# A change to a kernel

A Trainium2 kernel in raw Bass. Each change is traced through the code before it is run; then its result is given, and at the end why.

## The inputs

From the reference program:

~~~python
kernel_name = 'mk_adaln_d2_jaxref_r8_4f40ed'
~~~

The reference program's inputs, by name, type and shape:

~~~text
L0_attn_x: float32 [16, 512, 128]
L0_attn_w_attn: float32 [128, 384]
L0_attn_w_proj: float32 [128, 128]
L0_ffn_W_r: float32 [128, 128]
L0_ffn_W_k: float32 [128, 128]
L0_ffn_W_v: float32 [128, 128]
L0_ffn_mu_r: float32 [128]
L0_ffn_mu_k: float32 [128]
L0_c: float32 [16, 128]
L0_wmod: float32 [128, 768]
L1_attn_Wq: float32 [128, 128]
L1_attn_Wk: float32 [128, 128]
L1_attn_Wv: float32 [128, 128]
L1_attn_Wg: float32 [128, 128]
L1_attn_Wo: float32 [128, 128]
L1_attn_gn_w: float32 [128]
L1_attn_gn_b: float32 [128]
L1_ffn_Wqkv: float32 [384, 128]
L1_ffn_bqkv: float32 [384]
L1_ffn_Wo: float32 [128, 128]
L1_ffn_bo: float32 [128]
L1_ffn_g1: float32 [128]
L1_ffn_be1: float32 [128]
L1_ffn_g2: float32 [128]
L1_ffn_be2: float32 [128]
L1_ffn_Wg: float32 [8, 128]
L1_ffn_W1: float32 [8, 128, 512]
L1_ffn_b1: float32 [8, 512]
L1_ffn_W2: float32 [8, 512, 128]
L1_ffn_b2: float32 [8, 128]
L1_c: float32 [16, 128]
L1_wmod: float32 [128, 768]
~~~

## The kernel

This version passes the check below. Parts that the changes do not touch are left out, as marked.

~~~python
from contextlib import ExitStack
import concourse.bass as bass
from concourse import mybir
F32 = mybir.dt.float32
I32 = mybir.dt.int32
U32 = mybir.dt.uint32
ALU = mybir.AluOpType
ACT = mybir.ActivationFunctionType
AX = mybir.AxisListType
B, T, C = 16, 512, 128
P = 128
TPB = T // P
NT = B * TPB
H, D = 16, 8
# ... lines 15 to 26 left out
def wait(e, sem, value):
    if isinstance(value, int) and value <= 0:
        return
    e.wait_ge(sem, value)
def prologue(nc, A, K):
    with ExitStack() as ctx:
        sb = lambda n, s, d=F32: ctx.enter_context(nc.sbuf_tensor(n, s, d))
        sem = lambda n: ctx.enter_context(nc.semaphore(n))
# ... lines 35 to 60 left out
        def diagonals(e, g, done):
            if g >= 2:
                e.wait_ge(wg_ps, g - 1)
            e.tensor_tensor(diag[:, g % 2, :, :], K.ident[:, :].unsqueeze(1).to_broadcast([P, 4, P]),
                            gates[:, g // 4, 4 * (g % 4):4 * (g % 4) + 4].unsqueeze(2).to_broadcast([P, 4, P]),
                            ALU.mult).then_inc(done, 1)
        with nc.Block() as block:
            @block.sync
            def _(sp):
# ... lines 70 to 74 left out
                for g in range(4):
                    sp.dma_start(K.X[:, 16 * g:16 * g + 16, :],
# ... lines 77 to 85 left out
                sp.dma_start(K.blk[:, :, :], A["k_blk"].rearrange("p (h j) -> p h j", h=H)).then_inc(s_tab, 16)
# ... lines 87 to 90 left out
                sp.dma_start(bo_row[:, :], row(A["L1_ffn_bo"]).to_broadcast([P, P])).then_inc(s_v, 16)
# ... lines 92 to 153 left out
            def _(v):
# ... lines 155 to 159 left out
                def clamp(out, x, tmp):
                    link(v.scalar_tensor_tensor(out=tmp[0], in0=x, scalar=-1.0, in1=x, op0=ALU.mult, op1=ALU.max))
                    link(v.tensor_scalar(tmp[1], x, 0.0, 2.0, ALU.is_ge, ALU.mult))
                    link(v.tensor_scalar(tmp[0], tmp[0], GATE_MIN, None, ALU.max))
                    link(v.scalar_tensor_tensor(out=out, in0=tmp[1], scalar=-1.0, in1=tmp[0],
                                                op0=ALU.add, op1=ALU.mult))
                def x_stats(n):
                    if n % 16 == 0:
                        v.wait_ge(K.x_in[n // 16], 16)
                    tile_stats(v, K, K.X, n, stats)
# ... lines 170 to 172 left out
                v.tensor_copy(sc_rep[:, :, :], sc[:, 16:32].unsqueeze(1).to_broadcast([P, 8, 16])).then_inc(crep, 1)
# ... lines 174 to 177 left out
                for k in (CA0, CB0, CA1):
                    link(v.tensor_scalar(K.mod[:, k, :], K.mod[:, k, :], 1.0, None, ALU.add))
# ... lines 180 to 185 left out
                v.tensor_copy(bv_rep[:, :], K.cols[:, BV:BV + 1].to_broadcast([P, P])).then_inc(vrep, 1)
                v.wait_ge(tab_ps, 1)
                link(v.tensor_copy(K.tab[:, 0, :], ps[0][:, 0:P]))
                link(v.tensor_scalar(K.tab[:, 1, :], ps[0][:, P:2 * P], 1.0, None, ALU.add))
# ... lines 190 to 192 left out
                link(v.tensor_tensor(K.bo[:, :], ps[5][:, P:2 * P], bo_row[:, :], ALU.add))
def finish_stats_vector(v, K, var_ready, std_ready, rstd_ready, part=0, n=slice(0, NT)):
    mean0, m20, mean1, m21 = (K.bn[:, n, i] for i in (1, 2, 4, 5))
    v.tensor_tensor(K.diff[:, n], mean0, mean1, ALU.subtract).then_inc(var_ready, 1)
    v.tensor_tensor(K.var[:, n], m20, m21, ALU.add).then_inc(var_ready, 1)
    v.wait_ge(var_ready, 5 * part + 2)
    v.scalar_tensor_tensor(out=K.std[:, n], in0=K.diff[:, n], scalar=P / 4.0, in1=K.diff[:, n],
                           op0=ALU.mult, op1=ALU.mult).then_inc(var_ready, 1)
    v.wait_ge(var_ready, 5 * part + 3)
    v.tensor_tensor(K.var[:, n], K.var[:, n], K.std[:, n], ALU.add).then_inc(var_ready, 1)
    v.tensor_tensor(K.diff[:, n], mean0, mean1, ALU.add).then_inc(var_ready, 1)
    v.wait_ge(std_ready, part + 1)
    v.reciprocal(K.rstd[:, n], K.std[:, n]).then_inc(rstd_ready, 1)
    v.wait_ge(rstd_ready, 2 * part + 1)
    v.wait_ge(var_ready, 5 * part + 5)
    v.scalar_tensor_tensor(out=K.nmr[:, n], in0=K.diff[:, n], scalar=-0.5, in1=K.rstd[:, n],
                           op0=ALU.mult, op1=ALU.mult).then_inc(rstd_ready, 1)
def finish_stats_scalar(act, K, var_ready, std_ready, rstd_ready, part=0, n=slice(0, NT)):
    act.wait_ge(var_ready, 5 * part + 4)
    act.activation(K.std[:, n], K.var[:, n], ACT.Sqrt, bias=K.eps[:, 0:1], scale=1.0 / P).then_inc(std_ready, 1)
    act.wait_ge(rstd_ready, 2 * part + 2)
def tile_stats(v, K, x, n, done):
    v.bn_stats(K.bn[:, ds(n, 1), :].rearrange("p a f -> p (a f)"), x[:, ds(n, 1), :].rearrange("p a f -> p (a f)"))\
     .then_inc(done, 1)
def attention(nc, A, K, layer):
# ... lines 218 to 225 stand in the diff
        sem = lambda n: ctx.enter_context(nc.semaphore(f"a{layer}_{n}"))
        pb = lambda n: ctx.enter_context(nc.psum_tensor(f"a{layer}_{n}", [P, 512], F32))
        pS = [pb(f"pS{c}") for c in range(3)]
        pR, pT, pQ, pI, pO = pb("pR"), pb("pT"), pb("pQ"), pb("pI"), pb("pO")
        xn = sb("xn", [P, TPB, P])
# ... lines 231 to 242 stand in the diff
            ea = sb("ea", [P, 2, 2 * P])
            eb = sb("eb", [P, 2, 2 * P])
            den = sb("den", [P, H])
            wqkv = K.wqkv0[:, :]
        else:
            ra = sb("ra", [P, 2, 2 * P])
            rb = sb("rb", [P, 2, 2 * P])
            gate = sb("gate", [P, 2 * T])
            sq = sb("sq", [P, P])
            vs = sb("vs", [P, H])
            sd = sb("sd", [P, H])
# ... lines 254 to 260 stand in the diff
        gate_ps, gate_ready, rope_read, rope_b = sem("gate_ps"), sem("gate_ready"), sem("rope_read"), sem("rope_b")
        kv_ready, u_done, t_done, red_done = sem("kv_ready"), sem("u_done"), sem("t_done"), sem("red_done")
        p_done, r_ready, q_T, qT_ready = sem("p_done"), sem("r_ready"), sem("q_T"), sem("qT_ready")
        inter_ps, inter_ready = sem("inter_ps"), sem("inter_ready")
        den_done, rec_done, y_ready, y_T, yT_ready = (sem("den_done"), sem("rec_done"), sem("y_ready"),
                                                      sem("y_T"), sem("yT_ready"))
        aff_done, sq_done, var_done, sd_done = sem("aff_done"), sem("sq_done"), sem("var_done"), sem("sd_done")
        proj_ps, x_done, bn_done, x_out = sem("proj_ps"), sem("x_done"), sem("bn_done"), sem("x_out")
        gw_ready, gw_out = sem("gw_ready"), sem("gw_out")
        YT = P + H * J
        yT_read = yT_ready if layer == 0 else aff_done
        qk_free = qk_ready if layer == 0 else rope_read
        def tile(t, n):
            return t[:, ds(n, 1), :].rearrange("p a f -> p (a f)")
        def column(t, n):
            return t[:, ds(n, 1)]
        def near(b, t, d):
            if isinstance(b, int) and not 0 <= 4 * b + t + d < NT:
                return None
            return b + (t + d) // 4, (t + d) % 4
        def act_normalise(act, b, t):
            wait(act, xn_T, 4 * b - 3 + t)
            act.activation(xn[:, t, :], tile(K.X, 4 * b + t), ACT.Identity, bias=column(K.nmr, 4 * b + t),
                           scale=column(K.rstd, 4 * b + t)).then_inc(xn_ready, 1)
        def pe_transpose_x(pe, b):
            for t in range(TPB):
                pe.wait_ge(xn_ready, 4 * b + t + 1)
                if t == 0:
                    wait(pe, hT_ready if layer == 0 else gate_ready, b)
                pe.transpose(pT[:, t * P:(t + 1) * P], xn[:, t, :], K.ident[:, :]).then_inc(xn_T, 1)
        def act_modulate(act, b):
            act.wait_ge(xn_T, 4 * b + 4)
            wait(act, qkv_ps, 4 * b)
            if layer == 1:
# ... lines 295 to 297 left out
        def bank_of(b, t, start):
            return (pQ, pO, pI, pR)[t] if start else pQ
# ... lines 300 to 306 left out
        def act_qkv(act, b, t, start=False):
# ... lines 308 to 310 left out
            wait(act, kv_ready, m - 3)
            if t < 3:
                wait(act, p_done, 3 * b - 3 + t + 1)
            act.activation(vv[:, t, :, 0:D], pQ[:, 2 * P:3 * P].rearrange("p (h j) -> p h j", h=H),
                           ACT.Copy).then_inc(v_ready, 1)
            if layer == 0:
# ... lines 317 to 321 left out
        def slot_free(e, b, t):
            m = 4 * b + t
            wait(e, kv_ready, m - 3)
            wait(e, t_done, 3 * (m - 3))
# ... lines 326 to 329 left out
        def vec_qk(v, b, t, start=False):
            m = 4 * b + t
            pQ = bank_of(b, t, start)
            if layer == 0:
# ... lines 334 to 336 left out
                v.scalar_tensor_tensor(out=qk[:, t, :], in0=pQ[:, 0:2 * P], scalar=1.0, in1=eb[:, t % 2, :],
                                       op0=ALU.add, op1=ALU.max).then_inc(qk_ready, 1)
            else:
                v.wait_ge(v_ready, m + 1)
                wait(v, qk_ready, m - 1)
                v.tensor_tensor(ra[:, t % 2, :], pQ[:, 0:2 * P], K.rope_c[:, t, :], ALU.mult).then_inc(rope_b, 1)
                pv = pQ[:, 0:2 * P].rearrange("p (g u i) -> p g u i", u=2, i=D // 2)
                rv = rb[:, t % 2, :].rearrange("p (g u i) -> p g u i", u=2, i=D // 2)
                sv = K.rope_s[:, t, :].rearrange("p (g u i) -> p g u i", u=2, i=D // 2)
                v.tensor_tensor(rv[:, :, 0, :], pv[:, :, 1, :], sv[:, :, 0, :], ALU.mult).then_inc(rope_b, 1)
                v.tensor_tensor(rv[:, :, 1, :], pv[:, :, 0, :], sv[:, :, 1, :], ALU.mult).then_inc(rope_read, 1)
        def pool_rope(pool, b, t):
            m = 4 * b + t
            pool.wait_ge(rope_read, m + 1)
            pool.wait_ge(rope_b, 2 * m + 2)
            slot_free(pool, b, t)
            pool.tensor_tensor(qk[:, t, :], ra[:, t % 2, :], rb[:, t % 2, :], ALU.add).then_inc(qk_ready, 1)
        def pool_kv(pool, n, t):
            pool.wait_ge(qk_ready, n + 1)
# ... lines 356 to 367 stand in the diff
                          start=True, stop=True).then_inc(u_done, 1)
        def pe_inter(pe, b, t):
            pe.wait_ge(qT_ready, 3 * b + t)
            pe.wait_ge(r_ready, 3 * b + t)
            wait(pe, yT_read, 4 * b + t - 2)
            pe.matmul(pI[:, P:P + H * J], qT[:, :], R[:, :, :].rearrange("p h j -> p (h j)"),
                      start=True, stop=True).then_inc(inter_ps, 1)
        def pe_state_sum(pe, b, t):
            wait(pe, r_ready, 3 * b + t)
            pe.wait_ge(v_ready, 4 * b + t + 1)
            pe.matmul(pR[:, 0:H * J], qk[:, t, P:2 * P], vv[:, t, :, :].rearrange("p h j -> p (h j)"),
                      start=(t == 0), stop=True, skip_group_check=True).then_inc(p_done, 1)
        def pe_transpose_q(pe, b, t):
            pe.wait_ge(qk_ready, 4 * b + t + 1)
            wait(pe, inter_ready, 3 * b + t - 1)
            pe.transpose(pI[:, 0:P], qk[:, t, 0:P], K.ident[:, :]).then_inc(q_T, 1)
        def pe_transpose_y(pe, b, t):
            m = 4 * b + t
            pe.wait_ge(y_ready, m + 1)
            if t != 2 and near(b, t, 2):
                pe.wait_ge(inter_ready, 3 * b + (2, 3, None, 4)[t])
            else:
                wait(pe, yT_read, m)
            pe.transpose(pI[:, YT:YT + P], y[:, :], K.ident[:, :]).then_inc(y_T, 1)
        def pe_project(pe, b, t):
            m = 4 * b + t
            pe.wait_ge(yT_ready, m + 1)
            wait(pe, x_done, m)
            pe.matmul(pO[:, 0:P], yT[:, :], tile(K.wgate[:, 0 if layer == 0 else 2, :, :], b),
                      start=True, stop=True).then_inc(proj_ps, 1)
        def act_inter(act, b, t):
# ... lines 399 to 405 stand in the diff
            wait(act, inter_ps, 3 * b + t - 1)
            act.activation(qT[:, :], pI[:, 0:P], ACT.Copy).then_inc(qT_ready, 1)
        def act_yT(act, b, t):
            m = 4 * b + t
            act.wait_ge(y_T, m + 1)
            if layer == 0:
                wait(act, proj_ps, m)
                act.activation(yT[:, :], pI[:, YT:YT + P], ACT.Copy).then_inc(yT_ready, 1)
            else:
                wait(act, yT_ready, m)
                act.activation(yaff[:, :], pI[:, YT:YT + P], ACT.Identity, bias=K.cols[:, GN_B:GN_B + 1],
                               scale=K.cols[:, GN_W:GN_W + 1]).then_inc(aff_done, 1)
        def pool_gate(pool, b, t, half):
            m = 4 * b + t
            pool.wait_ge(aff_done, m + 1)
            pool.wait_ge(gate_ready, b + 1)
            wait(pool, proj_ps, m)
            pool.tensor_tensor(yT[:, :], yaff[:, :], gate[:, half * T + t * P:half * T + (t + 1) * P],
                               ALU.mult).then_inc(yT_ready, 1)
        def vec_products(v, b, t):
            n = 4 * b + t
            q = qk[:, t, 0:P].rearrange("p (h i) -> p h i", h=H)
# ... lines 428 to 461 stand in the diff
            v.tensor_scalar(den[:, :], nd[:, t % 2, :, D], EPS_DEN, None, ALU.add).then_inc(den_done, 1)
        def act_square(act, b, t):
            n = 4 * b + t
            act.wait_ge(red_done, n + 1)
            wait(act, var_done, n)
            act.activation(sq[:, :], nd[:, t % 2, :, :].rearrange("p h j -> p (h j)"), ACT.Square)\
               .then_inc(sq_done, 1)
        def act_sd(act, b, t):
            n = 4 * b + t
            act.wait_ge(var_done, n + 1)
            wait(act, rec_done, n)
            act.activation(sd[:, :], vs[:, :], ACT.Sqrt, bias=K.eps[:, 0:1], scale=1.0 / D).then_inc(sd_done, 1)
        def vec_var(v, n):
            v.wait_ge(sq_done, n + 1)
            wait(v, sd_done, n)
            v.tensor_reduce(vs[:, :], sq[:, :].rearrange("p (h j) -> p h j", h=H), AX.X, ALU.add)\
             .then_inc(var_done, 1)
        def vec_rec(v, n):
# ... lines 480 to 494 stand in the diff
            wait(v, x_done, m)
            x = tile(K.X, m)
            v.tensor_tensor(x, pO[:, 0:P], x, ALU.add).then_inc(x_done, 1)
        def act_gate(act, b, half):
            act.wait_ge(gate_ps, b + 1)
            wait(act, yT_ready, 4 * (b - 1))
            act.activation(gate[:, half * T:(half + 1) * T], pT[:, :], ACT.Silu).then_inc(gate_ready, 1)
        def pe_gate(pe, b):
            pe.wait_ge(hT_ready, b + 1)
            pe.matmul(pT[:, :], K.W[:, W_G1, :], hT[:, :], start=True, stop=True).then_inc(gate_ps, 1)
        def pe_batch(pe, b, last=False):
            for t in range(TPB):
                pe_states(pe, b, t)
# ... lines 508 to 515 left out
                if not last:
                    if layer == 1 and t == 1:
# ... lines 518 to 522 left out
                if t == 3 and not last and not (isinstance(b, int) and b == B - 2):
                    pe_transpose_x(pe, b + 2)
        def act_batch(act, b, half, last=False, more=True):
            for t in range(TPB):
# ... lines 527 to 534 left out
                if layer == 1 and near(b, t, -1):
# ... lines 536 to 540 left out
                if layer == 5 and t == 3 and more:
                    act_modulate(act, b + 2)
                if layer == 1:
# ... lines 544 to 547 left out
        def vec_batch(v, b, last=False):
            for t in range(TPB):
                before, out, done = near(b, t, -1), near(b, t, -3), near(b, t, -4)
                vec_products(v, b, t)
                if before:
                    vec_sum(v, *before)
                if layer == 0:
                    if t < 3:
                        vec_state(v, b, t)
                    if before:
                        vec_den(v, 4 * before[0] + before[1], before[1])
                if not last:
                    vec_qk(v, b + 1, t)
                if before:
                    if layer == 1:
                        vec_var(v, 4 * before[0] + before[1])
                    else:
                        vec_rec(v, 4 * before[0] + before[1])
                if layer == 1 and t < 3:
                    vec_state(v, b, t)
                if out:
                    vec_residual(v, *out)
                if before:
                    if layer == 1:
                        vec_rec(v, 4 * before[0] + before[1])
                    vec_y(v, 4 * before[0] + before[1], before[1])
                if layer == 0 and done:
                    tile_stats(v, K, K.X, 4 * done[0] + done[1], bn_done)
        def pool_batch(pool, b, half, last=False):
            for t in range(TPB):
                if not (last and t == 3):
                    pool_kv(pool, 4 * b + t + 1, (t + 1) % 4)
                if layer == 1:
                    if near(b, t, -3):
# ... lines 582 to 588 stand in the diff
                pe_transpose_x(pe, 0)
                for t in range(TPB):
                    pe_qkv(pe, 0, t, start=True)
                if layer == 1:
                    pe_gate(pe, 0)
                pe_transpose_x(pe, 1)
                pe.wait_ge(v_ready, 4)
                pe.wait_ge(qk_free, 4)
                pe_batch(pe, 0)
                with pe.Fori(1, B - 2) as b:
                    pe_batch(pe, b)
                pe_batch(pe, B - 2)
                pe_batch(pe, B - 1, last=True)
# ... lines 602 to 607 left out
            def _(act):
# ... lines 609 to 617 left out
                if layer == 1:
# ... lines 619 to 626 left out
                if layer == 1:
                    act_square(act, B - 1, 3)
                act_yT(act, B - 1, 2)
                if layer == 1:
                    act_sd(act, B - 1, 3)
                act_yT(act, B - 1, 3)
            @block.vector
            def _(v):
                v.memset(vv[:, :, :, :], 1.0).then_inc(ones_set, 1)
                finish_stats_vector(v, K, var_ready, std_ready, rstd_ready)
                for t in range(TPB):
                    vec_qk(v, 0, t, start=True)
                vec_batch(v, 0)
                with v.Fori(1, B - 1) as b:
                    vec_batch(v, b)
                vec_batch(v, B - 1, last=True)
                vec_sum(v, B - 1, 3)
                if layer == 0:
                    vec_den(v, NT - 1, 3)
                else:
                    vec_var(v, NT - 1)
                vec_rec(v, NT - 1)
                vec_y(v, NT - 1, 3)
                for t in (1, 2, 3):
                    vec_residual(v, B - 1, t)
                v.wait_ge(x_done, NT)
                if layer == 0:
                    for n in range(NT - 4, NT):
                        tile_stats(v, K, K.X, n, bn_done)
            @block.gpsimd
            def _(pool):
                if layer == 1:
                    pool.tensor_tensor(K.gw[:, :], K.rows[:, 2, :], K.tab[:, 2, :], ALU.mult).then_inc(gw_ready, 1)
                    for t in range(3):
                        pool_rope(pool, 0, t)
                pool_kv(pool, 0, 0)
                pool_batch(pool, 0, 0)
                with pool.Fori(0, B // 2 - 1) as i:
                    pool_batch(pool, 2 * i + 1, 1)
                    pool_batch(pool, 2 * i + 2, 0)
                pool_batch(pool, B - 1, 1, last=True)
                if layer == 1:
# ... lines 669 to 671 left out
            def _(sp):
                if layer == 0:
                    row = lambda v: v.rearrange("(a n) -> a n", a=1)
                    sp.dma_start(K.rope_c[:, :, :], A["k_rope_c"].rearrange("(t p) n -> p t n", p=P)).then_inc(tab_in, 16)
                    sp.dma_start(K.rope_s[:, :, :], A["k_rope_s"].rearrange("(t p) n -> p t n", p=P)).then_inc(tab_in, 16)
                    sp.dma_start(K.smask[:, :], A["k_smask"]).then_inc(tab_in, 16)
                    for i, v in enumerate(("g1", "be1", "g2", "be2")):
                        sp.dma_start(K.rows[:, i, :], row(A["L1_ffn_" + v]).to_broadcast([P, P])).then_inc(tab_in, 16)
                    sp.dma_start(K.w1[:, :, 0:DF], A["L1_ffn_W1"].rearrange("e d f -> d e f")).then_inc(tab_in, 16)
                    sp.dma_start(K.w2[:, :, :, :], A["L1_ffn_W2"].rearrange("e (c p) f -> p e c f", p=P)).then_inc(tab_in, 16)
                    sp.wait_ge(tab_in, 9 * 16)
                if layer == 1:
                    sp.wait_ge(gw_ready, 1)
                    rows = A["ys"][1:1 + B * T, :].rearrange("(g n p) f -> g p n f", p=P, n=4)
                    for g in range(NT // 4):
                        sp.dma_start(rows[g][:, :, 2 * P:], K.gw[:, :].unsqueeze(1).to_broadcast([P, 4, P])).then_inc(gw_out, 16)
                    with sp.Fori(0, B) as b:
                        sp.wait_ge(x_done, 4 * b + 4)
                        sp.dma_start(A["xs"].rearrange("(t p b) f -> b p t f", p=P, t=TPB)[ds(b, 1), :, :, :]
                                     .rearrange("o p t f -> (o p) t f"), K.X[:, ds(4 * b, 4), :]).then_inc(x_out, 16)
                    sp.wait_ge(x_out, 16 * B)
                    sp.wait_ge(gw_out, 16 * (NT // 4))
def token_shift_ffn(nc, A, K):
    with ExitStack() as ctx:
        sb = lambda n, s, d=F32: ctx.enter_context(nc.sbuf_tensor(f"f_{n}", s, d))
        sem = lambda n: ctx.enter_context(nc.semaphore(f"f_{n}"))
        pb = lambda n: [ctx.enter_context(nc.psum_tensor(f"f_{n}{i}", [P, 512], F32)) for i in range(2)]
        pT, pK, pR, pV = pb("pT"), pb("pK"), pb("pR"), pb("pV")
# ... lines 700 to 708 left out
        def act_normalise(act, b):
            for t in range(TPB):
                wait(act, xn_T, 4 * b - 3 + t)
                act.activation(xn[:, t, :], K.X[:, ds(4 * b + t, 1), :].rearrange("p a f -> p (a f)"), ACT.Identity,
# ... lines 713 to 728 left out
        def vec_mix(v, b, p):
            v.wait_ge(d_ready, b + 1)
            wait(v, k_ps, b - 1)
            v.scalar_tensor_tensor(out=xk[:, p, :], in0=d[:, p, :], scalar=K.cols[:, MU_K:MU_K + 1],
                                   in1=h[:, p, 0:T], op0=ALU.mult, op1=ALU.add).then_inc(xk_ready, 1)
            wait(v, r_ps, b - 1)
            v.scalar_tensor_tensor(out=xr[:, p, :], in0=d[:, p, :], scalar=K.cols[:, MU_R:MU_R + 1],
                                   in1=h[:, p, 0:T], op0=ALU.mult, op1=ALU.add).then_inc(xr_ready, 1)
        def pe_kr(pe, b, p):
# ... lines 738 to 742 left out
            for t in range(TPB):
                mm = pe.matmul(pR[p][:, t * P:(t + 1) * P], xr[:, p, t * P:(t + 1) * P], K.W[:, W_RT, :],
# ... lines 745 to 754 left out
        def act_sigmoid(act, b, p):
            act.wait_ge(r_ps, b + 1)
            wait(act, vm_ready, b - 1)
            act.activation(sg[:, p, :], pR[p][:, :], ACT.Sigmoid).then_inc(sg_ready, 1)
# ... lines 759 to 765 left out
        def vec_gate(v, b, p):
# ... lines 767 to 769 left out
            v.tensor_tensor(vm[:, p, :], pV[p][:, :], sg[:, p, :], ALU.mult).then_inc(vm_ready, 1)
        def vec_stats(v, b):
            for t in range(TPB):
                tile_stats(v, K, K.X, 4 * b + t, bn_done)
        def vec_residual(v, b, p):
            v.wait_ge(vm_ready, b + 1)
            x = K.X[:, ds(4 * b, 4), :].rearrange("p a f -> p (a f)")
            v.tensor_tensor(x, vm[:, p, :], x, ALU.add).then_inc(x_done, 1)
        def there(b):
            return not isinstance(b, int) or 0 <= b < B
# ... lines 780 to 795 left out
        def vec_step(v, s, p):
# ... lines 797 to 802 left out
            if there(s - 1):
                vec_residual(v, s - 1, 1 - p)
# ... lines 805 to 843 left out
def attend_batches(nc, A, K):
    G = NT // 4
    with ExitStack() as ctx:
        sb = lambda n, s, d=F32: ctx.enter_context(nc.sbuf_tensor(f"m_{n}", s, d))
        sem = lambda n: ctx.enter_context(nc.semaphore(f"m_{n}"))
        pb = lambda n: ctx.enter_context(nc.psum_tensor(f"m_{n}", [P, 512], F32))
        pT, pq, pk, pv, pS, pO, pU = pb("pT"), pb("pq"), pb("pk"), pb("pv"), pb("pS"), pb("pO"), pb("pU")
        xn, h1, h = (sb(n, [P, 4, P]) for n in ("xn", "h1", "h"))
# ... lines 852 to 870 left out
        flat = lambda t: t[:, :, :].rearrange("p a b -> p (a b)")
        over = lambda row: row.unsqueeze(1).to_broadcast([P, 4, P])
        PARTS = [(-3, 0, 1), (-2, 1, 2), (-1, 2, 4), (0, 4, 6), (2, 6, 10), (5, 10, 16)]
        x_groups = {-3: [0], -2: [1], -1: [2, 3], 0: [4, 5], 1: [6, 7], 2: [8, 9], 3: [10, 11], 4: [12, 13], 5: [14, 15]}
        def act_xn(act, g):
            wait(act, h1_ready, g)
            for t in range(4):
                act.activation(xn[:, t, :], K.X[:, ds(4 * g + t, 1), :].rearrange("p a f -> p (a f)"), ACT.Identity,
                               bias=K.nmr[:, ds(4 * g + t, 1)], scale=K.rstd[:, ds(4 * g + t, 1)]).then_inc(xn_ready, 1)
        def pool_h(pool, g):
            pool.wait_ge(xn_ready, 4 * g + 4)
            wait(pool, h_ready, g)
            pool.tensor_tensor(h1[:, :, :], xn[:, :, :], over(K.tab[:, 1, :]), ALU.mult).then_inc(h1_ready, 1)
# ... lines 884 to 886 left out
            pool.tensor_tensor(h[:, :, :], h1[:, :, :], over(K.tab[:, 0, :]), ALU.add).then_inc(h_ready, 1)
        def pool_h3(pool, g):
            pool.wait_ge(h_ready, g + 1)
            pool.tensor_tensor(K.U[:, ds(4 * g, 4), :], h[:, :, :], over(K.bo[:, :]), ALU.add).then_inc(h3_ready, 1)
        def pool_xb(pool, g):
            pool.wait_ge(xn_ready, 4 * g + 4)
            x = K.X[:, ds(4 * g, 4), :]
            pool.tensor_tensor(x, x, over(gb[:, :]), ALU.add).then_inc(xb_ready, 1)
        def pool_shift(pool, g):
            pool.wait_ge(mx_ready, g + 1)
            wait(pool, ex_ready, g)
            pool.tensor_tensor(s2[:, :, :], sm[:, :, :], mx[:, :].unsqueeze(2).to_broadcast([P, 16, 32]),
# ... lines 899 to 930 left out
        def sp_kx(sp, g):
            sp.wait_ge(kc_ready, g + 1)
            wait(sp, s_ps, g - 1)
            for hd in range(FH):
                rows = slice(32 * hd, 32 * hd + 32)
                sp.dma_start(kx[rows, g % 2, hd, :], kc[rows, g % 2, :]).then_inc(kx_in[g % 2], 16)
        def act_v(act, g):
            act.wait_ge(v_ps, g + 1)
            wait(act, o_ps, g - 3)
            act.activation(flat(v_[:, g % 4, :, :]), pv[:, :], ACT.Copy).then_inc(v_ready, 1)
        def pe_scores(pe, g):
# ... lines 942 to 944 left out
            for t in range(4):
                for c in range(4):
                    at = t * P + 32 * c
                    mm = pe.matmul(pS[32 * c:32 * c + 32, t * P:(t + 1) * P].rearrange("p (h s) -> p h s", h=FH),
# ... lines 949 to 951 left out
        def vec_scores(v, g):
            v.wait_ge(s_ps, g + 1)
            wait(v, s2_ready, g)
            v.scalar_tensor_tensor(out=sm[:, :, :], in0=pS[:, :].rearrange("p (a s) -> p a s", s=32),
                                   scalar=float(FD) ** -0.5, in1=K.smask[:, :].unsqueeze(1).to_broadcast([P, 16, 32]),
                                   op0=ALU.mult, op1=ALU.add).then_inc(sm_ready, 1)
        def vec_max(v, g):
            v.wait_ge(sm_ready, g + 1)
            v.tensor_reduce(mx[:, :], sm[:, :, :], AX.X, ALU.max).then_inc(mx_ready, 1)
        def act_exp(act, g):
            act.wait_ge(s2_ready, g + 1)
            wait(act, pn_ready, g)
            act.activation(flat(ex), flat(s2), ACT.Exp).then_inc(ex_ready, 1)
        def vec_total(v, g):
            v.wait_ge(ex_ready, g + 1)
            wait(v, rc_ready, g)
            v.tensor_reduce(sm_sum[:, :], ex[:, :, :], AX.X, ALU.add).then_inc(sum_ready, 1)
        def vec_reciprocal(v, g):
            v.wait_ge(sum_ready, g + 1)
            wait(v, pn_ready, g)
            v.reciprocal(rc[:, :], sm_sum[:, :]).then_inc(rc_ready, 1)
        def vec_probs(v, g):
            v.wait_ge(rc_ready, g + 1)
            wait(v, pc_ready, g)
            v.tensor_tensor(pn[:, :, :], ex[:, :, :], rc[:, :].unsqueeze(2).to_broadcast([P, 16, 32]),
                            ALU.mult).then_inc(pn_ready, 1)
# ... lines 978 to 982 left out
        def sp_ax(sp, g):
            sp.wait_ge(pc_ready, g + 1)
            wait(sp, o_ps, g - 1)
            for c in range(4):
                rows = slice(32 * c, 32 * c + 32)
                sp.dma_start(ax[rows, g % 2, c, :], pc[rows, g % 2, :, :].rearrange("p a s -> p (a s)"))\
                  .then_inc(ax_in[g % 2], 16)
        def pe_values(pe, g):
# ... lines 991 to 993 left out
            for t in range(4):
                for hd in range(FH):
                    at = t * P + 32 * hd
                    mm = pe.matmul(pO[32 * hd:32 * hd + 32, t * P:(t + 1) * P].rearrange("p (c s) -> p c s", c=4),
# ... lines 998 to 1000 left out
        def act_o(act, g):
            act.wait_ge(o_ps, g + 1)
            wait(act, w_ps, g)
            act.activation(oT[:, :], pO[:, :], ACT.Copy).then_inc(oT_ready, 1)
# ... lines 1005 to 1011 left out
        def vec_u(v, g):
# ... lines 1013 to 1016 left out
            v.tensor_tensor(u, pU[:, :], u, ALU.add).then_inc(u_ready, 1)
# ... lines 1018 to 1072 left out
        def run(e, step, before={}):
            for s in range(-3, G + 3):
                if s in before:
                    before[s]()
                step(e, s)
        with nc.Block() as block:
            @block.sync
            def _(sp):
                xs = A["xs"].rearrange("(g n p) f -> g p n f", p=P, n=4)
                for g in range(G):
                    sp.dma_start(K.X[:, 4 * g:4 * g + 4, :], xs[g]).then_inc(x_in[g], 16)
                rows = A["ys"][1:1 + B * T, :].rearrange("(g n p) f -> g p n f", p=P, n=4)
                def sp_rows(sp, g):
                    sp.wait_ge(xb_ready, g + 1)
                    sp.dma_start(rows[g][:, :, P:2 * P], K.X[:, 4 * g:4 * g + 4, :]).then_inc(row_out, 16)
# ... lines 1088 to 1102 left out
            def _(act):
                act.wait_ge(zeroed, 2)
                run(act, act_step, before={k: lambda part=part, lo=lo, hi=hi: finish_stats_scalar(
# ... lines 1106 to 1108 left out
            def _(v):
                def x_stats(k):
                    for g in x_groups.get(k, []):
                        v.wait_ge(x_in[g], 16)
                        for n in range(4 * g, 4 * g + 4):
                            tile_stats(v, K, K.X, n, stats)
# ... lines 1115 to 1119 left out
                run(v, vec_step, before={k: lambda k=k: x_stats(k) for k in x_groups})
            @block.gpsimd
            def _(pool):
                pool.memset(kx[:, :, :, :], 0.0).then_inc(zeroed, 1)
                pool.memset(ax[:, :, :, :], 0.0).then_inc(zeroed, 1)
                pool.tensor_tensor(gb[:, :], K.rows[:, 3, :], K.tab[:, 2, :], ALU.mult).then_inc(gate_done, 1)
                pool.wait_ge(gate_done, 1)
                run(pool, pool_step)
def route(nc, A, K, row, row_z, expert):
    G = NT // 4
    with ExitStack() as ctx:
        sb = lambda n, s, d=F32: ctx.enter_context(nc.sbuf_tensor(f"r_{n}", s, d))
        sem = lambda n: ctx.enter_context(nc.semaphore(f"r_{n}"))
        pb = lambda n: ctx.enter_context(nc.psum_tensor(f"r_{n}", [P, 512], F32))
        pT, pL, pR, pC = [pb("pT0"), pb("pT1")], [pb("pL0"), pb("pL1")], pb("pR"), pb("pC")
        yn, y1, yb = (sb(n, [P, 2, 4, P]) for n in ("yn", "y1", "yb"))
        yT = sb("yT", [P, 2, 4 * P])
        logits = sb("logits", [P, NT, E])
        ustrict, tie, iota, ones = sb("ustrict", [P, P]), sb("tie", [P, E]), sb("iota", [P, P]), sb("ones", [P, P])
        best, first = sb("best", [P, NT]), sb("first", [P, NT])
        hot, work = sb("hot", [P, NT, E]), sb("work", [P, NT, E])
        total, upto = sb("total", [P, E, NT]), sb("upto", [P, E, NT])
        tiles, ends, base = sb("tiles", [P, E]), sb("ends", [P, E]), sb("base", [P, E])
        after = sb("after", [P, SLOTS, E])
        posf, expf = sb("posf", [P, NT]), sb("expf", [P, SLOTS])
        place, place_a, place_b = (sb(n, [P, NT], I32) for n in ("place", "place_a", "place_b"))
        a_of, b_of, ids = sb("a_of", [P, NT]), sb("b_of", [P, NT]), sb("ids", [P, NT])
        at_a, at_b = sb("at_a", [P, NT, SLOTS]), sb("at_b", [P, 2, 8, P])
# ... lines 1148 to 1153 left out
        tab_in, yn_ready, y1_ready, yb_ready, y_ready = (sem("tab_in"), sem("yn_ready"), sem("y1_ready"),
                                                         sem("yb_ready"), sem("y_ready"))
        y_T, yT_ready, l_ps, l_ready, chain, hot_ready, c_ps = (sem("y_T"), sem("yT_ready"), sem("l_ps"), sem("l_ready"),
                                                                sem("chain"), sem("hot_ready"), sem("c_ps"))
        over = lambda row: row.unsqueeze(1).to_broadcast([P, 4, P])
# ... lines 1159 to 1180 left out
        def vec_y(v, g, s):
            v.wait_ge(yn_ready, 4 * g + 4)
            wait(v, yb_ready, g - 1)
            wait(v, y_ready, g - 1)
            v.tensor_tensor(y1[:, s, :, :], yn[:, s, :, :], over(K.rows[:, 0, :]), ALU.mult).then_inc(y1_ready, 1)
            v.wait_ge(y1_ready, g + 1)
            wait(v, y_T, g - 1)
            v.tensor_tensor(yb[:, s, :, :], y1[:, s, :, :], over(K.rows[:, 1, :]), ALU.add).then_inc(yb_ready, 1)
# ... lines 1189 to 1192 left out
        def pool_y(pool, g, s):
            pool.wait_ge(y1_ready, g + 1)
            pool.tensor_tensor(K.U[:, ds(4 * g, 4), :], y1[:, s, :, :], over(K.rows[:, 1, :]), ALU.add)\
                .then_inc(y_ready, 1)
        def there(g):
            return not isinstance(g, int) or 0 <= g < G
# ... lines 1199 to 1221 left out
        with nc.Block() as block:
            @block.sync
            def _(sp):
                sp.dma_start(ustrict[:, :], A["k_ustrict"]).then_inc(tab_in, 16)
                sp.dma_start(tie[:, :], A["k_tie"]).then_inc(tab_in, 16)
                sp.dma_start(iota[:, :], A["k_iota"]).then_inc(tab_in, 16)
                sp.dma_start(K.w1[:, :, DF + FC:], A["L1_ffn_b2"].rearrange("(a e) f -> a e f", a=1)
                             .to_broadcast([P, E, P])).then_inc(tab_in, 16)
                sp.dma_start(ids[:, :], A["k_ids"]).then_inc(tab_in, 16)
                sp.wait_ge(zero_set, 1)
                sp.dma_start(A["ys"][0:1, :], zero_row[:, :]).then_inc(y_out, 16)
                rows = A["ys"][1:1 + B * T, :].rearrange("(g n p) f -> g p n f", p=P, n=4)
                with sp.Fori(0, G) as g:
                    sp.wait_ge(y_ready, g + 1)
                    sp.dma_start(rows[ds(g, 1), :, :, 0:P].rearrange("o p n f -> (o p) n f"), K.U[:, ds(4 * g, 4), :])\
                      .then_inc(y_out, 16)
                sp.wait_ge(y_out, 16 * (G + 1))
                sp.wait_ge(tab_in, 5 * 16)
# ... lines 1240 to 1246 left out
            def _(pe):
                run(pe, pe_step)
                pe.wait_ge(hot_ready, 1)
                pe.wait_ge(tab_in, 5 * 16)
                h = hot[:, :, :].rearrange("p n e -> p (n e)")
                pe.matmul(pR[:, :], ustrict[:, :], h, start=True, stop=True).then_inc(c_ps, 1)
                pe.matmul(pC[:, :], ones[:, :], h, start=True, stop=True).then_inc(c_ps, 1)
                for q in range(8):
                    pe.wait_ge(at_b_done, q + 1)
                    for n in range(8 * q, 8 * q + 8):
                        pe.wait_ge(at_a_done, n + 1)
                        mm = pe.matmul(pT[0][:, 0:SLOTS], at_b[:, q % 2, n % 8, :], at_a[:, n, :],
                                       start=(n == 0), stop=(n == NT - 1))
# ... lines 1260 to 1267 left out
            def _(v):
# ... lines 1269 to 1279 left out
                v.wait_ge(tab_in, 5 * 16)
                by_e = lambda t: t.unsqueeze(2).to_broadcast([P, NT, E])
                by_n = lambda t: t.unsqueeze(1).to_broadcast([P, NT, E])
                link(v.tensor_reduce(best[:, :], logits[:, :, :], AX.X, ALU.max))
                link(v.tensor_tensor(work[:, :, :], logits[:, :, :], by_e(best[:, :]), ALU.is_ge))
                link(v.tensor_tensor(hot[:, :, :], work[:, :, :], by_n(tie[:, :]), ALU.mult))
                link(v.tensor_reduce(first[:, :], hot[:, :, :], AX.X, ALU.max))
                link(v.tensor_tensor(work[:, :, :], by_n(tie[:, :]), by_e(first[:, :]), ALU.is_equal))
# ... lines 1288 to 1290 left out
                for e in range(E):
                    link(v.tensor_tensor_scan(upto[:, e, :], ones[:, 0:NT], total[:, e, :], 0.0, ALU.mult, ALU.add))
                w = work[:, :, :].rearrange("p n e -> p (n e)").rearrange("p (e n) -> p e n", e=E)
                link(v.tensor_scalar(expf[:, 0:NT], iota[:, 0:NT], float(P), None, ALU.mult))
                link(v.tensor_tensor(w, upto[:, :, NT - 1:NT].to_broadcast([P, E, NT]),
                                     expf[:, 0:NT].unsqueeze(1).to_broadcast([P, E, NT]), ALU.is_gt))
                link(v.tensor_reduce(tiles[:, :], w, AX.X, ALU.add))
                link(v.tensor_tensor_scan(ends[:, :], ones[:, 0:E], tiles[:, :], 0.0, ALU.mult, ALU.add))
                link(v.tensor_tensor(base[:, :], ends[:, :], tiles[:, :], ALU.subtract))
                link(v.tensor_scalar(base[:, :], base[:, :], float(P), None, ALU.mult))
                link(v.tensor_tensor(total[:, :, :], upto[:, :, :], total[:, :, :], ALU.subtract))
                link(v.tensor_tensor(total[:, :, :], total[:, :, :], base[:, :].unsqueeze(2).to_broadcast([P, E, NT]),
                                     ALU.add))
                link(v.tensor_tensor(work[:, :, :], pR[:, :].rearrange("p (n e) -> p n e", e=E),
                                     total[:, :, :].rearrange("p e n -> p n e"), ALU.add))
                link(v.tensor_tensor(work[:, :, :], work[:, :, :], hot[:, :, :], ALU.mult))
                link(v.tensor_reduce(posf[:, :], work[:, :, :], AX.X, ALU.add))
# ... lines 1308 to 1315 left out
                for q in range(8):
                    wait(v, row_ps, q - 1)
                    v.tensor_tensor(at_b[:, q % 2, :, :], b_of[:, 8 * q:8 * q + 8].unsqueeze(2).to_broadcast([P, 8, P]),
                                    iota[:, :].unsqueeze(1).to_broadcast([P, 8, P]), ALU.is_equal).then_inc(at_b_done, 1)
                    for n in range(8 * q, 8 * q + 8):
                        v.tensor_scalar(at_a[:, n, :], iota[:, 0:SLOTS], a_of[:, n:n + 1], ids[:, n:n + 1],
                                        ALU.is_equal, ALU.mult).then_inc(at_a_done, 1)
                link(v.tensor_tensor(after[:, :, :], ends[:, :].unsqueeze(1).to_broadcast([P, SLOTS, E]),
                                     iota[:, 0:SLOTS].unsqueeze(2).to_broadcast([P, SLOTS, E]), ALU.is_le))
                link(v.tensor_reduce(expf[:, :], after[:, :, :], AX.X, ALU.add))
# ... lines 1326 to 1338 left out
                link(v.tensor_tensor(rowf[:, :], at_batch[:, :], at_step[:, :], ALU.add))
                link(v.tensor_tensor(row_z[:, :], at_tile[:, :], rowf[:, :], ALU.add))
def experts(nc, A, K, out):
    with ExitStack() as ctx:
        sb = lambda n, s, d=F32: ctx.enter_context(nc.sbuf_tensor(f"e_{n}", s, d))
# ... lines 1344 to 1346 left out
def run_experts(nc, A, K, row, row_z, expert, out):
    ROWS = 12
    AHEAD = 7
    with ExitStack() as ctx:
        sb = lambda n, s, d=F32: ctx.enter_context(nc.sbuf_tensor(f"x_{n}", s, d))
        sem = lambda n: ctx.enter_context(nc.semaphore(f"x_{n}"))
        pb = lambda n: ctx.enter_context(nc.psum_tensor(f"x_{n}", [P, 512], F32))
# ... lines 1354 to 1358 left out
        sd, rs = sb("sd", [P, 4]), sb("rs", [P, 2, 4])
# ... lines 1360 to 1385 left out
        def pool_yb(pool, j):
# ... lines 1387 to 1389 left out
            pool.tensor_tensor(yb[:, j % 4, :], yl[:, j % ROWS, 0:P], w1[:, j % 4, DF + FC:], ALU.add).then_inc(yb_ready, 1)
# ... lines 1391 to 1406 left out
        def vec_h(v, j):
            v.wait_ge(h_ps, j + 1)
            wait(v, z_ps, j - 1)
            for c in range(2):
                a = v.tensor_scalar(hT[:, j % 2, half + c * P:half + (c + 1) * P], pB[j % 2][:, c * P:(c + 1) * P],
                                    w1[:, j % 4, DF + 2 + c:DF + 3 + c], 0.0, ALU.add, ALU.max)
# ... lines 1413 to 1421 left out
        def vec_u(v, j):
# ... lines 1423 to 1425 left out
            v.tensor_tensor(u[:, j % 8, :], pZ[j % 2][:, 0:P], yb[:, j % 4, :], ALU.add).then_inc(u_ready, 1)
# ... lines 1427 to 1436 left out
        def act_sd(act, r):
            act.wait_ge(mv_ready, 4 * r + 4)
            wait(act, rs_ready, r)
            act.activation(sd[:, :], mv[:, r % 2, :, 1], ACT.Sqrt, bias=K.eps[:, 0:1]).then_inc(sd_ready, 1)
        def vec_rs(v, r):
            v.wait_ge(sd_ready, r + 1)
            wait(v, o_ready, 4 * (r - 1))
            v.reciprocal(rs[:, r % 2, :], sd[:, :]).then_inc(rs_ready, 1)
        def vec_tm(v, j):
# ... lines 1446 to 1448 left out
            v.scalar_tensor_tensor(out=tm[:, j % 2, :], in0=u[:, j % 8, :], scalar=mv[:, r % 2, s, 0:1],
                                   in1=yl[:, j % ROWS, 2 * P:], op0=ALU.subtract, op1=ALU.mult).then_inc(tm_ready, 1)
        def vec_o(v, j):
# ... lines 1452 to 1456 left out
            v.scalar_tensor_tensor(out=o[:, s, :], in0=tm[:, j % 2, :], scalar=rs[:, r % 2, s:s + 1],
                                   in1=yl[:, j % ROWS, P:2 * P], op0=ALU.mult, op1=ALU.add).then_inc(o_ready, 1)
# ... lines 1459 to 1545 left out
def constants():
# ... lines 1547 to 1552 left out
    k["k_centre"] = (np.eye(P) - (i[:, None] // D == i[None, :] // D) / D).astype(np.float32)
    k["k_blk"] = np.repeat((i[:, None] // D == np.arange(H)[None, :]).astype(np.float32), 9, axis=1)
    inv = (np.float32(1.0) / np.float32(10000.0) ** (np.arange(0, D, 2, dtype=np.float32) / np.float32(D))).astype(np.float32)
# ... lines 1556 to 1558 left out
    sin[:, :D // 2] *= -1.0
    gam = 1.0 - 2.0 ** (-5.0 - np.arange(H))
    t = np.arange(T)[:, None, None]
    up = gam[None, :, None] ** t * D ** -0.5
    down = gam[None, :, None] ** (-t)
    for name, f in (("k_rope_c", cos), ("k_rope_s", sin)):
        q = (f[:, None, :] * up).reshape(T, P)
        kk = (f[:, None, :] * down).reshape(T, P)
        k[name] = np.concatenate([q, kk], axis=1).astype(np.float32)
# ... lines 1568 to 1571 left out
    k["k_ids"] = (1 + P * np.arange(NT)[None, :] + i[:, None]).astype(np.float32)
# ... lines 1573 to 1580 left out
def build(nc, A, out):
    K = Kept()
    with ExitStack() as ctx:
        sb = lambda n, s, d=F32: ctx.enter_context(nc.sbuf_tensor(n, s, d))
        sem = lambda n: ctx.enter_context(nc.semaphore(n))
        K.X = sb("X", [P, NT, P])
        K.bn, K.diff, K.var, K.std = sb("bn", [P, NT, 6]), sb("diff", [P, NT]), sb("var", [P, NT]), sb("std", [P, NT])
        K.rstd, K.nmr, K.eps = sb("rstd", [P, NT]), sb("nmr", [P, NT]), sb("eps", [P, 1])
# ... lines 1589 to 1592 left out
        K.bo, K.rows, K.smask = sb("bo", [P, P]), sb("rows", [P, 4, P]), sb("smask", [P, 32])
        K.w1, K.w2 = sb("w1", [P, E, DF + FC + P]), sb("w2", [P, E, FC, P])
        K.x_in = [sem(f"x_in{g}") for g in range(4)]
        with ExitStack() as early:
# ... lines 1597 to 1599 left out
            K.blk = sb2("blk", [P, H, 9])
# ... lines 1601 to 1606 left out
        K.U = sb("U", [P, NT, P])
# ... lines 1608 to 1620 left out
def kernel(**inputs):
# ... lines 1622 to 1626 left out
    for name in _INS:
        a = np.ascontiguousarray(inputs[name])
        arrays[f"in_{name}_dram"] = a
        A[name] = nc.dram_tensor(f"in_{name}_dram", a.shape, mybir.dt.from_np(a.dtype), kind="ExternalInput").ap()
    for name, a in constants().items():
        arrays[f"in_{name}_dram"] = a
        A[name] = nc.dram_tensor(f"in_{name}_dram", a.shape, mybir.dt.from_np(a.dtype), kind="ExternalInput").ap()
    A["xs"] = nc.dram_tensor("xs", (B * T, C), F32, kind="Internal").ap()
    A["ys"] = nc.dram_tensor("ys", (B * T + 1, 3 * C), F32, kind="Internal").ap()
# ... lines 1636 to 1639 left out
~~~

## The check

Each version is built for the chip and then run in the instruction-level simulator with its race detector on. The run must end, and the outputs must be finite and agree with the reference within bounds. A version can fail by a data race, a semaphore race, a deadlock, NaN or inf, wrong values, a read of memory that it has not written, or a refusal by the build. The simulator fills memory that was never written with NaN and refuses most reads of bytes that still belong to an earlier tile.

## Change 1, to the kernel above

~~~diff
--- before.py
+++ after.py
@@ -218,8 +218,6 @@
     J = 9 if layer == 0 else 8
     SC = D * J
     heads = [(0, 6), (6, 11), (11, 16)]
-    banks_halved = 3
-    HH = heads[banks_halved - 1][1]
     sh, scl = (SA0, CA0) if layer == 0 else (SA1, CA1)
     with ExitStack() as ctx:
         sb = lambda n, s, d=F32: ctx.enter_context(nc.sbuf_tensor(f"a{layer}_{n}", s, d))
@@ -231,12 +229,12 @@
         hT = sb("hT", [P, TPB * P])
         qk = sb("qk", [P, TPB, 2 * P])
         vv = sb("vv", [P, TPB, H, J])
-        kv = sb("kv", [P, 2, H, D, J])
-        tt = sb("tt", [P, 2, H, D + 1, J])
+        kv = sb("kv", [P, 2, H, J, D])
+        tt = sb("tt", [P, 2, H, J, D + 1])
         R = sb("R", [P, H, J])
         qT = sb("qT", [P, P])
         nd = sb("nd", [P, 2, H, J])
-        rec = sb("rec", [P, H])
+        rec = pR[:, 256:256 + H]
         y = sb("y", [P, P])
         yT = sb("yT", [P, P])
         if layer == 0:
@@ -254,7 +252,7 @@
             yaff = sb("yaff", [P, P])
             wqkv = K.W[:, W_Q1:W_V1 + 1, :].rearrange("p a b -> p (a b)")
         var_ready, std_ready, rstd_ready = sem("var"), sem("std"), sem("rstd")
-        half_done, tab_in = sem("half_done"), sem("tab_in")
+        tab_in = sem("tab_in")
         xn_ready, xn_T, hT_ready = sem("xn_ready"), sem("xn_T"), sem("hT_ready")
         qkv_ps, v_ready, e_ready, qk_ready = sem("qkv_ps"), sem("v_ready"), sem("e_ready"), sem("qk_ready")
         ones_set, relu_done = sem("ones_set"), sem("relu_done")
@@ -356,12 +354,12 @@
             pool.wait_ge(v_ready, n + 1)
             wait(pool, u_done, 3 * (n - 1))
             kk = qk[:, t, P:2 * P].rearrange("p (h i) -> p h i", h=H)
-            pool.tensor_tensor(kv[:, t % 2, :, :, :], kk.unsqueeze(3).to_broadcast([P, H, D, J]),
-                               vv[:, t, :, :].unsqueeze(2).to_broadcast([P, H, D, J]), ALU.mult).then_inc(kv_ready, 1)
+            pool.tensor_tensor(kv[:, t % 2, :, :, :], kk.unsqueeze(2).to_broadcast([P, H, J, D]),
+                               vv[:, t, :, :].unsqueeze(3).to_broadcast([P, H, J, D]), ALU.mult).then_inc(kv_ready, 1)
         def pe_states(pe, b, t):
             n = 4 * b + t
             pe.wait_ge(kv_ready, n + 1)
-            flat = kv[:, t % 2, :, :, :].rearrange("p h i j -> p (h i j)")
+            flat = kv[:, t % 2, :, :, :].rearrange("p h j i -> p (h j i)")
             for c, (h0, h1) in enumerate(heads):
                 wait(pe, t_done, 3 * (n - 1) + c + 1)
                 pe.matmul(pS[c][:, 0:(h1 - h0) * SC], K.utri[:, :], flat[:, h0 * SC:h1 * SC],
@@ -399,7 +397,7 @@
             n = 4 * b + t
             act.wait_ge(inter_ps, 3 * b + t)
             wait(act, red_done, n - 1)
-            act.activation(tt[:, t % 2, :, D, :], pI[:, P:P + H * J].rearrange("p (h j) -> p h j", h=H),
+            act.activation(tt[:, t % 2, :, :, D], pI[:, P:P + H * J].rearrange("p (h j) -> p h j", h=H),
                            ACT.Copy).then_inc(inter_ready, 1)
         def act_qT(act, b, t):
             act.wait_ge(q_T, 3 * b + t)
@@ -428,34 +426,24 @@
             wait(v, red_done, n - 1)
             for c, (h0, h1) in enumerate(heads):
                 v.wait_ge(u_done, 3 * n + c + 1)
-                v.tensor_tensor(tt[:, t % 2, h0:h1, 0:D, :],
-                                pS[c][:, 0:(h1 - h0) * SC].rearrange("p (h i j) -> p h i j", i=D, j=J),
-                                q[:, h0:h1, :].unsqueeze(3).to_broadcast([P, h1 - h0, D, J]),
+                v.tensor_tensor(tt[:, t % 2, h0:h1, :, 0:D],
+                                pS[c][:, 0:(h1 - h0) * SC].rearrange("p (h j i) -> p h j i", i=D, j=J),
+                                q[:, h0:h1, :].unsqueeze(2).to_broadcast([P, h1 - h0, J, D]),
                                 ALU.mult).then_inc(t_done, 1)
         def vec_state(v, b, t):
             v.wait_ge(p_done, 3 * b + t + 1)
             wait(v, inter_ps, 3 * b + t)
             v.tensor_tensor(R[:, :, :], pR[:, 0:H * J].rearrange("p (h j) -> p h j", h=H), K.blk[:, :, 0:J],
                             ALU.mult).then_inc(r_ready, 1)
-        def pool_halve(pool, b, t):
-            n = 4 * b + t
-            pool.wait_ge(t_done, 3 * n + banks_halved)
-            pool.tensor_tensor(tt[:, t % 2, 0:HH, D // 2:D, :], tt[:, t % 2, 0:HH, D // 2:D, :],
-                               tt[:, t % 2, 0:HH, 0:D // 2, :], ALU.add).then_inc(half_done, 1)
         def vec_sum(v, b, t):
             n = 4 * b + t
-            v.wait_ge(half_done, n + 1)
             v.wait_ge(t_done, 3 * n + 3)
             rows = D
             if t > 0:
                 v.wait_ge(inter_ready, 3 * b + t)
                 rows = D + 1
             wait(v, y_ready, n - 1)
-            for h0, h1, first in ((0, HH, D // 2), (HH, H, 0)):
-                if h0 < h1:
-                    red = v.tensor_reduce(nd[:, t % 2, h0:h1, :], tt[:, t % 2, h0:h1, first:rows, :]
-                                          .rearrange("p h i j -> p h j i"), AX.X, ALU.add)
-            red.then_inc(red_done, 1)
+            v.tensor_reduce(nd[:, t % 2, :, :], tt[:, t % 2, :, :, 0:rows], AX.X, ALU.add).then_inc(red_done, 1)
         def vec_den(v, n, t):
             v.wait_ge(red_done, n + 1)
             wait(v, rec_done, n)
@@ -480,15 +468,15 @@
             wait(v, y_ready, n)
             if layer == 0:
                 v.wait_ge(den_done, n + 1)
-                v.reciprocal(rec[:, :], den[:, :]).then_inc(rec_done, 1)
+                v.reciprocal(rec, den[:, :]).then_inc(rec_done, 1)
             else:
                 v.wait_ge(sd_done, n + 1)
-                v.reciprocal(rec[:, :], sd[:, :]).then_inc(rec_done, 1)
+                v.reciprocal(rec, sd[:, :]).then_inc(rec_done, 1)
         def vec_y(v, n, t):
             v.wait_ge(rec_done, n + 1)
             wait(v, y_T, n)
             v.tensor_tensor(y[:, :].rearrange("p (h j) -> p h j", h=H), nd[:, t % 2, :, 0:D],
-                            rec[:, :].unsqueeze(2).to_broadcast([P, H, D]), ALU.mult).then_inc(y_ready, 1)
+                            rec.unsqueeze(2).to_broadcast([P, H, D]), ALU.mult).then_inc(y_ready, 1)
         def vec_residual(v, b, t):
             m = 4 * b + t
             v.wait_ge(proj_ps, m + 1)
@@ -582,7 +570,6 @@
                         pool_gate(pool, *near(b, t, -3), half if t == 3 else 1 - half)
                     if near(b, t, 3):
                         pool_rope(pool, *near(b, t, 3))
-                pool_halve(pool, b, t)
         with nc.Block() as block:
             @block.tensor
             def _(pe):
~~~

### Trace

**Step 1. The hunks, in order.**
- `banks_halved` and `HH` go.
- `kv` becomes `[P, 2, H, J, D]` and `tt` becomes `[P, 2, H, J, D + 1]`; the sizes are unchanged.
- `rec` moves from SBUF to `pR[:, 256:256 + H]`, columns 256 to 271 of the bank of `pR`.
- Semaphore `half_done` goes.
- `pool_kv` multiplies in (h, j, i) order, and `pe_states` flattens the same way.
- `act_inter` writes `tt[:, t % 2, :, :, D]`.
- `vec_products` writes `tt[..., 0:D]` from pS in (h, j, i) order.
- `pool_halve` goes with its call, and `vec_sum` becomes a single reduce.
- `vec_rec` and `vec_y` use the new `rec`.

**Step 2. Does the new layout agree everywhere?** `kk.unsqueeze(2)` gives [P, H, 1, D] and `vv...unsqueeze(3)` gives [P, H, J, 1]; both broadcast to [P, H, J, D]. Flat offset h0·SC stays right, since SC = D·J = 72 in layer 0 and 64 in layer 1. Bank pS0 takes 6·72 = 432 columns, under 512. `vec_products` reads "p (h j i)" with q broadcast over j, so the product index i matches q's i. `act_inter` puts the inter term in slot D of the last axis. `tt[:, t % 2, :, :, 0:rows]` reduces over i, with rows = 8 at t = 0 and 9 otherwise. The values agree, and the stale slot D at t = 0 is not read.

**Step 3. Does dropping `pool_halve` leave a wait unmet or an order lost?** The only printed waiter on `half_done` was `vec_sum`, and that wait is gone. `vec_sum` keeps `v.wait_ge(t_done, 3 * n + 3)` and `inter_ready`, so both writers of `tt` are covered. Reuse of a `tt` slot by tile n follows the reduce of n-2 through `wait(v, red_done, n - 1)` and the same wait in `act_inter`. Pool's `kv` slot is held by `u_done` 3(n-1), which covers n-2. The Pool rope slot is covered by `t_done` 3(m-3). Those close without the removed instruction.

**Step 4. Is `rec` legal in PSUM?** `pR` exists before the line `rec = pR[:, 256:256 + H]`. Writer and reader are both on VectorE with fp32. `vec_y` has `nd` in SBUF and `rec` in PSUM: one PSUM tensor input, within the Trainium skill's PSUM limit. GpSimd never touches it. A `start=True` matmul clears written bits, not data, and covers only columns 0 to 143, so the values survive if nothing collides.

**Step 5. Who else uses the bank at the start?** `bank_of` gives pR to tile 3 of batch 0, so columns 256 to 383 hold its V part, overlapping `rec`. PE does `pe.wait_ge(v_ready, 4)` and `qk_free` before `pe_batch(pe, 0)`. The first `vec_rec` follows `vec_products(0, 0)`, which needs `u_done` from that batch. The start read is over by then.

**Step 6. Who uses the bank in the loop?** `pe_state_sum(b, t)` writes `pR[:, 0:H * J]` for t = 0, 1, 2 after `wait(pe, r_ready, 3 * b + t)` and `v_ready`. Before the change only `vec_state` read the bank, with the pair p_done / r_ready guarding both directions. Now `vec_rec` writes it and `vec_y` reads it, later in the same Vector trip. The Trainium skill's PSUM page says a TensorE write and a VectorE access to one bank and quadrant collide even at disjoint columns. The question is whether the next state sum is ordered after them.

**Step 7. First trips, layer 0.** Vector trip 1 of batch 0 runs `vec_products(0,1)`, `vec_sum(0,0)`, `vec_state(0,1)`, which takes r_ready to 2, then `vec_den`, `vec_qk(1,1)`, `vec_rec(0,0)`, `vec_y(0,0)`. `pe_state_sum(0,2)` needs r_ready 2 and v_ready 3. The former is raised before `vec_rec(0,0)`. `pe_states(0,2)` ahead of it needs t_done 4 to 6, raised by `vec_products(0,1)`, earlier still. So these waits let the matmul into pR while Vector writes and reads `rec` in the same bank and all quadrants.

**Step 8. Could another PE wait order them?** The candidate is `pe.wait_ge(y_ready, m + 1)` in `pe_transpose_y`. For tile (0,0) the same function waits inter_ready 2, raised by `act_inter(0,2)`, which needs `pe_inter(0,2)`. So the y(0,0) transpose comes on PE after `pe_inter(0,2)`. It would protect `pe_state_sum(0,2)` only if that matmul came after it too. Those call lines of `pe_batch` are left out. `pe_inter(0,2)` itself waits `yT_read` for only 4·0+2-2 = 0, so it gives no help. `pe_project` trails the transpose.

**Step 9. A middle trip and the batch edge.** In batch b, trip 3, Vector runs `vec_rec(b,2)` and has no `vec_state`. `pe_state_sum(b+1,0)` needs r_ready 3b+3, raised in trip 2. `pe_states(b+1,0)` needs t_done of tile (b,3), raised at the head of trip 3. Neither reaches `vec_y(b,2)`. In layer 1, `vec_state(b,t)` again stands before `vec_rec`, which then waits for ScalarE's `sd_done`, widening the window. At the end, `vec_rec(B-1,3)` has no state sum after it and is clean.

**Step 10. The opposite direction.** State sum (b,t) for t < 3 is complete before `vec_rec` of trip t, because `vec_state(b,t)` waits p_done first. Only the following state sum is exposed. No added semaphore tells PE that `rec` has been consumed: `rec_done` is waited on by Vector and, in layer 1, ScalarE, and by nothing printed on PE.

**Step 11. Weighing.** Layout, shapes and the reduction look right, and no wait is orphaned. The likely failure is the pR bank: a PE state sum not ordered with the Vector write or read of `rec`. The one escape is a hidden PE order that puts each y transpose ahead of the state sum of its trip. Nothing printed requires that, and the separate r_ready guard reads as if the state sum depended on `vec_state` alone. The forecast is a PSUM bank conflict reported as a data race, met in layer 0's first batches.

Verdict before the run: it fails with a data race (chance of passing: 9 in 100).

### Result

The version failed with a data race.

~~~text
PsumBankConflict: PSUM bank conflict (core 0): DVE WRITE(a0_pR) and the earlier PE WRITE(a0_pR) both use PSUM bank 3, partitions 0-31, and nothing orders them: the earlier instruction is PE instruction #102 and engine DVE is only synchronized with PE instructions through #96.
Prior Instruction I-455 :  PE Matmult wait:S[a0_v_ready]>=3 out=[dt.float32@a0_pR_set:[[512, 128], [1, 144]]] in=[dt.float32@a0_vv_set+288:[[576, 128], [1, 144]], dt.float32@a0_qk_set+640:[[1024, 128], [1, 128]]] start_tensor_calc=False stop_tensor_calc=True tile_size=(128, 128) tile_position=(0, 0)  update:S[a0_p_done]++1
Current Instruction I-1630 : DVE Reciprocal wait:S[a0_den_done]>=1 out=[dt.float32@a0_pR_set+256:[[512, 128], [1, 16]]] in=[dt.float32@a0_den_set:[[16, 128], [1, 16]]]  update:S[a0_rec_done]++1
~~~

## Trying a fix

Step 7 found this. PE #102, `v_ready` 3 with `vv` +288 and `qk` +640, is `pe_state_sum(0,2)`; the DVE Reciprocal, `den_done` 1, is `vec_rec(0,0)`, synchronized only through #96. `rec = pR[:, 256:256 + H]` set it off. PE writes every PSUM bank, so `rec` needs SBUF.

~~~diff
--- before.py
+++ after.py
@@ -235,5 +235,5 @@
         qT = sb("qT", [P, P])
         nd = sb("nd", [P, 2, H, J])
-        rec = pR[:, 256:256 + H]
+        rec = sb("rec", [P, H])[:, :]
         y = sb("y", [P, P])
         yT = sb("yT", [P, P])
~~~

`vec_rec` and `vec_y` then leave the bank of `pR` alone in both layers, and `rec_done` and `y_ready` still order the two Vector accesses. The slice keeps `rec` usable as written in both. SBUF returns to the total of the passing version, as `kv` and `tt` keep their sizes. The remaining risk is a hidden order that `pool_halve` supplied, or a layout slip; steps 2 and 3 found neither, so a pass is likely. Chance of passing: 90 in 100.

The patched version passed the check.

The run confirms that the conflict on the bank of `pR` is gone and that the new layout and the loss of `pool_halve` pass; the patched version was not run on a chip. The patch cures the fault and gives up one part of the change, `rec` in PSUM. "so `rec` needs SBUF" is too strong: a PSUM bank would also do, given waits that order every other engine's accesses to that bank and quadrant against both accesses of `rec`.

## Why change 1 failed

The deciding rule, in the message and on the Trainium skill's PSUM page alike, is that PSUM is guarded by bank and quadrant, not by address: disjoint columns still conflict. Before the change `rec` had SBUF of its own that PE never touched, so in the loop, on the bank of `pR`, `p_done` and `r_ready` had only `vec_state` to keep apart from the state sums.

A chip would be harmed when the two overlap (not run): the page reports PSUM_COLLISION, status 1004 and mostly dropped Vector writes.

The trace in hindsight. The forecast was right, and step 7 decided it: it named the very pair in the message. Recounted against the code, its r_ready 2 and t_done 4 to 6 hold, as do step 8's inter_ready 2 and yT_read bound 0 and step 2's 432 columns.

Step 8 left open the call order in `pe_batch`, whose lines are left out. The first result settles it: no y transpose orders that state sum after `rec`. Step 9's batch edge and layer 1 case were not run to a report, and its placing of `pe_states(b+1,0)` before the state sum leans on the same hidden lines. The trace named no second fault, and the patched version showed none; its pass bears out steps 2 and 3.

To carry over. When a scratch tile moves from SBUF into a spare column range of a PSUM bank, check every access that another engine makes to the same bank and quadrant, before and after, for an order against both the write and the last read of the scratch, since waits made for the bank's old users need not give it.
